# A change to a kernel

A Trainium2 kernel in raw Bass. Each change is traced through the code before it is run; then its result is given, and at the end why.

## The inputs

From the reference program:

~~~python
kernel_name = 'mk_xattn_ffn_d4_seqx_r4_09db22'
~~~

The reference program's inputs, by name, type and shape:

~~~text
x: float32 [4, 512, 256]
ctx_1024: float32 [4, 64, 256]
L0_xattn_Wq: float32 [256, 256]
L0_xattn_bq: float32 [256]
L0_xattn_Wkv: float32 [256, 512]
L0_xattn_bkv: float32 [512]
L0_xattn_Wo: float32 [256, 256]
L0_xattn_bo: float32 [256]
L0_ffn_router_w: float32 [256, 8]
L0_ffn_gate_proj: float32 [8, 256, 704]
L0_ffn_up_proj: float32 [8, 256, 704]
L0_ffn_down_proj: float32 [8, 704, 256]
L1_xattn_fm_w: float32 [16, 16]
L1_xattn_fm_b: float32 [16]
L1_xattn_fc_w: float32 [256, 512]
L1_xattn_fc_b: float32 [256]
L1_ffn_w_ln1: float32 [256]
L1_ffn_w_ln2: float32 [256]
L1_ffn_W_kvd: float32 [256, 64]
L1_ffn_W_qd: float32 [256, 64]
L1_ffn_W_ku: float32 [64, 128]
L1_ffn_W_qu: float32 [64, 128]
L1_ffn_W_vu: float32 [64, 256]
L1_ffn_W_ropeq: float32 [64, 128]
L1_ffn_W_ropek: float32 [256, 128]
L1_ffn_W_o: float32 [256, 256]
L1_ffn_Wg_s: float32 [256, 256]
L1_ffn_Wu_s: float32 [256, 256]
L1_ffn_Wd_s: float32 [256, 256]
L1_ffn_Wg_r: float32 [7, 256, 256]
L1_ffn_Wu_r: float32 [7, 256, 256]
L1_ffn_Wd_r: float32 [7, 256, 256]
L1_ffn_W_router: float32 [256, 7]
L1_ffn_routing_bias: float32 [7]
L2_ffn_w_gate: float32 [704, 256]
L2_ffn_w_up: float32 [704, 256]
L2_ffn_w_down: float32 [256, 704]
L3_xattn_w_q: float32 [256, 256]
L3_xattn_b_q: float32 [256]
L3_xattn_w_k: float32 [256, 256]
L3_xattn_b_k: float32 [256]
L3_xattn_w_v: float32 [256, 256]
L3_xattn_b_v: float32 [256]
L3_xattn_w_o: float32 [256, 256]
L3_xattn_b_o: float32 [256]
L3_ffn_Wg: float32 [256, 8]
L3_ffn_W1: float32 [8, 256, 512]
L3_ffn_W2: float32 [8, 256, 512]
L3_ffn_W3: float32 [8, 512, 256]
~~~

## The kernel

This version passes the check below. Parts that the changes do not touch are left out, as marked.

~~~python
from contextlib import ExitStack
import numpy as np
import concourse.bass as bass
from concourse import mybir
ALU = mybir.AluOpType
ACT = mybir.ActivationFunctionType
F32 = mybir.dt.float32
BF16 = mybir.dt.bfloat16
I32 = mybir.dt.int32
U32 = mybir.dt.uint32
AX_X = mybir.AxisListType.X
P = 128
B, S, D = 4, 512, 256
T = B * S // P
TB = S // P
# ... lines 16 to 22 left out
NE = 8
TOP = 2
LN_EPS, RMS_EPS, L2_EPS = 1e-5, 1e-5, 1e-12
ROUTED = (TOP * B * S + NE * (P - 1)) // P
SLOTS = ROUTED * P
# ... lines 28 to 30 left out
def _constants():
    p = np.arange(P)
    parts = {
        "ident": np.eye(P),
        "before": (p[:, None] < p[None, :]),
        "ones": np.ones((P, P)),
        "causal": np.where(p[:, None] >= p[None, :], 0.0, NEG),
        "head8": (p[:, None] // HD == np.arange(HC)[None, :]),
        "head4": (p[:, None] % (P // 2) // HD == np.arange(HC // 2)[None, :]),
        "parity": (p[:, None] // L == np.arange(2)[None, :]),
        "iota8": np.tile(np.arange(NE), (P, 1)),
        "full": np.tile(np.arange(T) * P, (P, 1)),
# ... lines 43 to 49 stand in the diff
    r = p // H
    inv = np.float32(1.0) / np.float32(10000.0) ** (np.arange(0, HH, 2, dtype=np.float32) / np.float32(HH))
    freqs = np.arange(S, dtype=np.float32)[None, :] * inv[r % (HH // 2)][:, None].astype(np.float32)
    parts["cos"] = np.cos(freqs)
    parts["sin"] = np.sin(freqs)
    at = 0
    for k, v in parts.items():
        CONST[k] = (at, at + v.shape[1])
        at += v.shape[1]
    return np.concatenate([np.asarray(v, np.float32) for v in parts.values()], axis=1)
def positive(n):
    return not isinstance(n, int) or n > 0
# ... lines 62 to 74 left out
def bcast(ap, axis, n):
    ap = ap.unsqueeze(axis)
    shape = list(ap.shape)
    shape[axis] = n
    return ap.broadcast_to(shape)
# ... lines 80 to 83 left out
def build(nc, ctx, ins, out):
    def sb(name, shape, dt=F32):
        return ctx.enter_context(nc.sbuf_tensor(name, shape, dt))
    consts = sb("consts", [P, ins["consts"].shape[1]])
    def const(k):
        return consts[:, CONST[k][0]:CONST[k][1]]
    ident, ones = const("ident"), const("ones")
    x = sb("x", [P, T, D])
    inner = sb("inner", [P, T, D])
    xn = sb("xn", [P, T, D])
    xnT = sb("xnT", [P, KC, T * P])
    ctx_tok = sb("ctx_tok", [L, B, D])
    ctxT = sb("ctxT", [P, KC, B, L])
    ctxT2 = sb("ctxT2", [P, KC, B, 2, L])
    st6 = sb("stats", [P, T, 6])
    ident_h = sb("ident_h", [P, P], BF16)
# ... lines 100 to 107 stand in the diff
    rows_got = [pool_sem(f"rows_got{r}") for r in range(RING)]
    rows_out = [pool_sem(f"rows_out{j}") for j in range(2)]
    blocks_before = [0, 0]
    class Small:
        pass
    w = Small()
    loads = []
# ... lines 115 to 151 left out
    with ExitStack() as st:
        sem = Semaphores(nc, st, "p")
        loaded, made, tr_done, tr_copied, prep = (sem(n) for n in (
# ... lines 155 to 158 left out
        with nc.Block() as block:
# ... lines 160 to 173 left out
            def _(dve):
                dve.wait_ge(loaded, 16 * FIRST)
                nc.vector.tensor_tensor(w.fm[:].rearrange("p (h d) -> p h d", d=HD), bcast(fm_rows[:], 1, HC),
                                        bcast(const("head8"), 2, HD), ALU.mult).then_inc(made, 1)
                nc.vector.tensor_copy(ident_h[:], ident).then_inc(prep, 1)
                nc.vector.tensor_copy(causal_h[:], const("causal")).then_inc(prep, 1)
                nc.vector.tensor_copy(before_h[:], const("before")).then_inc(prep, 1)
# ... lines 181 to 198 left out
    def normalise(tag, x, xn, rms_weight=None, router=None, stats=None, stats_of_xn=None, arriving=None):
        with ExitStack() as st:
            sem = Semaphores(nc, st, tag)
            tmp = lambda n, s: st.enter_context(nc.sbuf_tensor(f"{tag}_{n}", s, F32))
            stats_done, step, rooted, xn_ready, turned, copied = (sem(n) for n in (
# ... lines 204 to 208 left out
            if router is not None:
                lp, wr, E = router
                lt = [st.enter_context(nc.psum_tensor(f"{tag}_lt{j}", [E, S], F32)) for j in range(2)]
                lts = st.enter_context(nc.sbuf_tensor(f"{tag}_lts", [E, B, S], F32))
                lt_made, lt_copied = sem("lt_made"), sem("lt_copied")
# ... lines 214 to 298 left out
    def cross_attention(tag, wq, wk, wv, wo, bq, bk, bv, bo, features=False, loads=()):
# ... lines 300 to 304 left out
        with ExitStack() as st:
            sem = Semaphores(nc, st, tag)
            tmp = lambda n, s: st.enter_context(nc.sbuf_tensor(f"{tag}_{n}", s, F32))
            ps = lambda n, s: st.enter_context(nc.psum_tensor(f"{tag}_{n}", s, F32))
# ... lines 309 to 312 left out
            qb, yb = ps("qb", [P, 4, P]), ps("yb", [P, D])
# ... lines 314 to 316 left out
            k_made, k_done, k_spread, v_made, v_done, v_exp, v_spread = (sem(n) for n in (
                "kmade", "kdone", "kspread", "vmade", "vdone", "vexp", "vspread"))
            with nc.Block() as block:
# ... lines 320 to 341 left out
                def _(act):
                    if features:
                        act.wait_ge(k_made, 1)
                        for c in range(KC):
                            nc.scalar.activation(kT[:, 2 * c:2 * c + 2].rearrange("p g b l -> p (g b l)"), ob[c][:], ACT.Exp,
                                                 bias=w.fmb_signs[:, 0:1]).then_inc(k_done, 1)
# ... lines 348 to 357 left out
                def _(dve):
# ... lines 359 to 364 left out
                    for b in range(B):
                        dve.wait_ge(v_made, b + 1)
                        src = sc[b // 2][:, b % 2, 0:D]
                        if features:
                            nc.vector.tensor_tensor(vz[:, b, :].rearrange("p (h d) -> p h d", d=HD),
                                                    src.rearrange("p (h d) -> p h d", d=HD),
                                                    bcast(w.fmb_row[:], 1, H), ALU.add).then_inc(v_done, 1)
# ... lines 372 to 398 left out
            q_made, q_done, sc_made, max_done, less_done, exp_done, sum_done, rec_done, pt_made, pt_half, o_made, \
                o_done, ot_made, ot_done, y_made, added = (sem(n) for n in (
# ... lines 401 to 403 left out
            with nc.Block() as block:
# ... lines 405 to 484 left out
                def _(act):
                    def queries(t, j):
                        act.wait_ge(q_made, t + 1)
                        if features:
                            nc.scalar.activation(qT[:, j], qb[:], ACT.Exp, bias=w.fmb_signs[:, 0:1]).then_inc(q_done, 1)
# ... lines 490 to 527 left out
                def _(dve):
                    def less_maximum(t, j):
# ... lines 530 to 533 left out
                        nc.vector.tensor_tensor(pr[j][:], s3, bcast(mx[:], 2, L), ALU.subtract).then_inc(less_done, 1)
# ... lines 535 to 539 left out
                    def divide(t, j):
                        dve.wait_ge(rec_done, t + 1)
                        dve.wait_ge(o_made, t + 1)
                        nc.vector.tensor_tensor(ho[:], ob[j][:].rearrange("p (h d) -> p h d", d=VD),
                                                bcast(rs[j][:], 2, VD), ALU.mult).then_inc(o_done, 1)
                    def add(t):
                        dve.wait_ge(y_made, t + 1)
                        nc.vector.tensor_tensor(x[:, t, :], yb[:], x[:, t, :], ALU.add).then_inc(added, 1)
# ... lines 548 to 575 left out
    def latent_attention(tag, x):
# ... lines 577 to 579 left out
        with ExitStack() as st:
            sem = Semaphores(nc, st, tag)
            tmp = lambda n, s: st.enter_context(nc.sbuf_tensor(f"{tag}_{n}", s, F32))
            ps = lambda n, s: st.enter_context(nc.psum_tensor(f"{tag}_{n}", s, F32))
            stack = [st.enter_context(nc.sbuf_tensor(f"{tag}_stack_{n}", [P, 2 * HC, S], BF16)) for n in "kq"]
            parts = nc.dram_tensor(f"{tag}_parts", [2, PARTS, B, HD, H, S], BF16, kind="Internal").ap()
            stack_in = sem("stack_in")
# ... lines 587 to 603 left out
            with ExitStack() as s2:
                sem2 = Semaphores(nc, s2, f"{tag}p")
                ps2 = lambda n, s: s2.enter_context(nc.psum_tensor(f"{tag}p_{n}", s, F32))
# ... lines 607 to 614 left out
                lp = [ps2(f"lp{n}", [P, S]) for n in range(2)]
# ... lines 616 to 621 left out
                with nc.Block() as block:
                    @block.tensor
                    def _(pe):
# ... lines 625 to 630 left out
                        def tokens_products(b):
# ... lines 632 to 637 left out
                            for n, wd in ((0, w.kvd), (1, w.qd)):
                                from_tokens(lp[n][0:LAT, :], lambda k: wd[:, k, :], b).then_inc(lat_made, 1)
                        def latent_products(b):
# ... lines 641 to 645 left out
                            for n, wu in ((0, w.ku), (1, w.qu)):
                                from_latent(lp[n][:], wu[:], n).then_inc(plain_made, 1)
# ... lines 648 to 660 left out
                    def _(act):
                        with act.Fori(0, B) as b:
                            for n in range(2):
                                act.wait_ge(lat_made, b * 2 + n + 1)
                                nc.scalar.copy(lat[n][:], lp[n][0:LAT, :]).then_inc(lat_done, 1)
# ... lines 666 to 669 left out
                    def _(dve):
                        def rotate(b):
                            dve.wait_ge(kx_made, b + 1)
                            nc.vector.tensor_tensor(t1[0], pa[0][:], const("cos"), ALU.mult).then_inc(cos_k, 1)
                            dve.wait_ge(kr_made, b + 1)
                            nc.vector.tensor_tensor(t2[0], pr_[0][:], const("sin"), ALU.mult).then_inc(sin_k, 1)
                            dve.wait_ge(qx_made, b + 1)
                            nc.vector.tensor_tensor(t1[1], pa[1][:], const("cos"), ALU.mult).then_inc(cos_q, 1)
                            dve.wait_ge(qr_made, b + 1)
                            nc.vector.tensor_tensor(t2[1], pr_[1][:], const("sin"), ALU.mult).then_inc(sin_q, 1)
                        def split_parts(b, kind):
# ... lines 681 to 683 left out
                            for n in range(2):
# ... lines 685 to 688 left out
                                dve.wait_ge(stored[n][kind], 16 * (b + 1))
# ... lines 690 to 717 left out
                    def _(sp):
                        for n in range(2):
                            for kind in range(2):
                                sp.sem_inc(stored[n][kind], 16)
                        rows = parts.rearrange("n t b (k d) h s -> n (b k) (d h) t s", k=2)
                        for o in range(B * 2):
# ... lines 724 to 726 left out
                            if o == 3:
                                for n in range(2):
                                    for kind in range(2):
                                        sp.wait_ge(stored[n][kind], 32)
                                load_stacks(sp, 0)
                        for n in range(2):
                            for kind in range(2):
                                sp.wait_ge(stored[n][kind], 16 * (B + 1))
# ... lines 735 to 738 left out
            with ExitStack() as s2:
                sem2 = Semaphores(nc, s2, f"{tag}a")
                ps2 = lambda n, s: s2.enter_context(nc.psum_tensor(f"{tag}a_{n}", s, F32))
# ... lines 742 to 752 left out
                sc_made, max_done, exp_done, rec_done, scaled, t_made, even_copied, odd_copied, cleared, v_laid, v_used, \
                    y_copied = (sem2(n) for n in (
                        "sc", "max", "exp", "rec", "scaled", "t", "tce", "tco", "clr", "vl", "vu", "y"))
                HEADS, CHUNKS = B * H, B * KC
                with nc.Block() as block:
# ... lines 758 to 791 left out
                    def _(act):
                        def probabilities(n):
                            for m, q in enumerate(reversed(range(TB))):
                                act.wait_ge(max_done, n * TB + m + 1)
                                nc.scalar.activation(pr[:, n & 1, of_query[q]], sc[q][:, 0:(q + 1) * P], ACT.Exp,
                                                     bias=nm[:, q:q + 1], accum_out=sums[:, n & 1, q:q + 1]).then_inc(exp_done, 1)
# ... lines 798 to 805 left out
                        def copy_outputs(o, at):
                            act.wait_ge(v_used, o * HC + HC + 2)
                            nc.scalar.copy(yT[:, at[0], at[1]], ob[:]).then_inc(y_copied, 1)
# ... lines 809 to 847 left out
                    def _(pe):
# ... lines 849 to 881 left out
                        pe.sem_inc(y_copied, 1)
# ... lines 883 to 885 left out
                        with pe.Fori(0, CHUNKS - 1) as o:
                            for h in range(HC):
# ... lines 888 to 890 left out
                                if h == 0:
                                    pe.wait_ge(y_copied, o + 1)
                                values(n - 1, h)
                        for n in range((CHUNKS - 1) * HC + 1, HEADS):
# ... lines 895 to 897 left out
                            if n == (CHUNKS - 1) * HC + 1:
                                pe.wait_ge(y_copied, CHUNKS)
# ... lines 900 to 902 left out
    def project_tokens(tag, yT, wo, x):
        with ExitStack() as st:
            sem = Semaphores(nc, st, tag)
            BANKS = 4
            op = [st.enter_context(nc.psum_tensor(f"{tag}_op{j}", [P, D], F32)) for j in range(BANKS)]
            made, added = sem("made"), sem("added")
# ... lines 909 to 928 left out
    def experts(tag, layer, x, wr, w_gate, w_up, w_down, F, rms_weight=None, shared=None, bias=None, outer=None,
                beside=None):
        E = NE - 1 if shared else NE
        NB = ROUTED
        into = x if outer is None else outer
        assert NB % 2 == 1
        with ExitStack() as st:
            tmp = lambda n, s, dt=F32: st.enter_context(nc.sbuf_tensor(f"{tag}_{n}", s, dt))
            wt = [tmp(f"wt{k}", [P, T]) for k in range(TOP)]
# ... lines 938 to 954 stand in the diff
                with nc.Block() as block:
                    if beside is not None:
                        @block.tensor
                        def _(pe):
                            beside.turn(pe)
                        @block.scalar
                        def _(act):
                            beside.copy(act)
                    @block.gpsimd
# ... lines 964 to 976 stand in the diff
                    def _(dve):
                        for n in range(T * TOP):
# ... lines 979 to 989 stand in the diff
                        nc.vector.bn_stats(st6[:, T - 1, :], into[:, T - 1, :])
    def shared_expert(tag, w_gate, w_up, w_down, F, into):
        FC = F // P
        with ExitStack() as st:
            sem = Semaphores(nc, st, tag)
            tmp = lambda n, s: st.enter_context(nc.sbuf_tensor(f"{tag}_{n}", s, F32))
            ps = lambda n, s: st.enter_context(nc.psum_tensor(f"{tag}_{n}", s, F32))
            wg, wu, wd = tmp("wg", [P, KC, F]), tmp("wu", [P, KC, F]), tmp("wd", [P, FC, D])
            sg, hT = tmp("sg", [P, FC, S]), [tmp(f"hT{j}", [P, FC, S]) for j in range(2)]
            gp, up, yp = ps("gp", [P, FC, S]), ps("up", [P, FC, S]), [ps(f"yp{j}", [P, 2, D]) for j in range(2)]
            loaded, gate_made, up_made, sg_done, h_done, y_made, added = (sem(n) for n in (
                "loaded", "gate", "up", "sg", "h", "y", "added"))
            with nc.Block() as block:
                @block.sync
                def _(sp):
                    for dst, src in ((wg, w_gate), (wu, w_up), (wd, w_down)):
                        sp.dma_start(dst[:], src.rearrange("(k p) n -> p k n", p=P)).then_inc(loaded, 16)
                @block.tensor
                def _(pe):
                    def product(wm, dst, b, done):
                        for f in range(FC):
                            for k in range(KC):
                                last = nc.tensor.matmul(dst[:, f, :], wm[:, k, f * P:(f + 1) * P], xnT[:, k, b * S:(b + 1) * S],
# ... lines 1013 to 1049 left out
                def _(dve):
# ... lines 1051 to 1057 left out
                        last.then_inc(h_done, 1)
                    def add(b):
                        for g in range(2):
                            dve.wait_ge(y_made, b * 2 + g + 1)
                            tiles = slice(b * TB + g * 2, b * TB + g * 2 + 2)
                            nc.vector.tensor_tensor(into[:, tiles, :], yp[g][:], into[:, tiles, :], ALU.add).then_inc(added, 1)
                    hidden(0)
                    for b in range(1, B):
# ... lines 1066 to 1072 stand in the diff
            tmp = lambda n, s, dt=F32: st.enter_context(nc.sbuf_tensor(f"{tag}r_{n}", s, dt))
            ps = lambda n, s: st.enter_context(nc.psum_tensor(f"{tag}r_{n}", s, F32))
            lg, lb = tmp("lg", [P, T, NE]), tmp("lb", [P, T, NE])
            m8, i8, i8f = tmp("m8", [P, T, 8]), tmp("i8", [P, T, 8], U32), tmp("i8f", [P, T, 8])
            oh = [tmp(f"oh{k}", [P, T, NE]) for k in range(TOP)]
            both, base, pick = tmp("both", [P, T, NE], BF16), tmp("base", [P, T, NE]), [tmp(f"pick{k}", [P, T, NE]) for k in range(TOP)]
            sf = [tmp(f"sf{k}", [P, T]) for k in range(TOP)]
            cnt, over, nb, part, first = tmp("cnt", [P, NE]), tmp("over", [P, NE, T]), tmp("nb", [P, NE]), \
                tmp("part", [P, NE, NE]), tmp("first", [P, NE])
            past, own = tmp("past", [P, ROUTED, NE - 1]), tmp("own", [P, ROUTED])
            diff, tot = tmp("diff", [P, T]), tmp("tot", [P, T])
            rank, count = ps("rank", [P, T, NE]), ps("count", [P, NE])
            place_i, place, at_i, at = ([tmp(f"{n}{k}", [P, T], dt) for k in range(TOP)] for n, dt in (
                ("place_i", U32), ("place", F32), ("at_i", U32), ("at", F32)))
            place_hot = [tmp(f"place_hot{k}", [P, T, P], BF16) for k in range(TOP)]
# ... lines 1088 to 1093 stand in the diff
                "lgd", "prob", "max", "idx", "step", "rank", "count", "wt"))
            with nc.Block() as block:
                @block.tensor
                def _(pe):
                    pe.wait_ge(step, 4)
                    nc.tensor.matmul(rank[:], before_h[:], both[:], start=True, stop=False)
                    for t in range(T - 1):
                        last = nc.tensor.matmul(rank[:, t + 1:T, :], ones_h[:], bcast(both[:, t, :], 1, T - 1 - t), start=False,
# ... lines 1102 to 1106 left out
                    pe.wait_ge(hot, 3 * TOP)
                    for t in range(T):
                        for k in range(TOP):
                            last = nc.tensor.matmul(found[:], place_hot[k][:, t, :], numbers[k][:, t, :, :],
                                                    start=(t + k == 0), stop=(t == T - 1 and k == TOP - 1))
                    last.then_inc(token_made, 1)
                @block.sync
                def _(sp):
                    sp.dma_start(x_rows.rearrange("(t p) d -> p t d", p=P), xn[:]).then_inc(sent, 16)
                    sp.wait_ge(sent, 16)
                @block.gpsimd
                def _(pool):
                    if outer is not None:
# ... lines 1120 to 1126 stand in the diff
                    if bias is not None:
                        act.wait_ge(lg_done, 2)
                        nc.scalar.activation(lg[:, :, 0:E], lb[:, :, 0:E], ACT.Sigmoid).then_inc(prob_done, 1)
                    else:
                        act.wait_ge(weighed, 1)
                        for k in range(TOP):
                            nc.scalar.activation(wt[k][:], diff[:], ACT.Sigmoid, scale=(1.0, -1.0)[k]).then_inc(weighed, 1)
                @block.vector
                def _(dve):
                    if E < NE:
                        nc.vector.memset(lg[:], NEG).then_inc(lg_done, 1)
                    if bias is not None:
                        nc.vector.tensor_tensor(lb[:, :, 0:E], lp[:, :, 0:E], bcast(bias[:], 1, T), ALU.add).then_inc(lg_done, 1)
                        dve.wait_ge(prob_done, 1)
                    else:
                        nc.vector.tensor_copy(lg[:], lp[:]).then_inc(lg_done, 1)
# ... lines 1143 to 1151 left out
                    for k in range(TOP):
                        nc.vector.tensor_tensor(oh[k][:], bcast(i8f[:, :, k], 2, NE), bcast(const("iota8"), 1, T),
                                                ALU.is_equal).then_inc(step, 1)
                    dve.wait_ge(step, 3)
                    nc.vector.tensor_tensor(both[:], oh[0][:], oh[1][:], ALU.add).then_inc(step, 1)
                    if bias is None:
# ... lines 1158 to 1168 left out
                    nc.vector.tensor_tensor(over[:], bcast(cnt[:], 2, T), bcast(const("full"), 1, NE), ALU.is_gt).then_inc(step, 1)
# ... lines 1170 to 1183 left out
                    nc.vector.tensor_tensor(past[:, 0:NB, 0:E - 1], bcast(const("iotab")[:, 0:NB], 2, E - 1),
                                            bcast(first[:, 1:E], 1, NB), ALU.is_ge).then_inc(step, 1)
                    dve.wait_ge(step, 13)
                    for k in range(TOP):
                        nc.vector.tensor_reduce(sf[k][:], pick[k][:], AX_X, ALU.add).then_inc(step, 1)
                    dve.wait_ge(step, 14)
                    nc.vector.tensor_reduce(own[:, 0:NB], past[:, 0:NB, 0:E - 1], AX_X, ALU.add).then_inc(step, 1)
                    dve.wait_ge(step, 16)
                    for k in range(TOP):
                        nc.vector.tensor_copy(slot[k][:], sf[k][:]).then_inc(step, 1)
                    dve.wait_ge(step, 17)
                    nc.vector.tensor_copy(owner[:, 0:NB], own[:, 0:NB]).then_inc(step, 1)
                    dve.wait_ge(step, 19)
                    for k in range(TOP):
                        nc.vector.tensor_scalar(place_i[k][:], slot[k][:], P - 1, None, ALU.bitwise_and).then_inc(step, 1)
                    for k in range(TOP):
                        nc.vector.tensor_scalar(at_i[k][:], slot[k][:], P.bit_length() - 1, None, ALU.logical_shift_right)\
                            .then_inc(step, 1)
                    dve.wait_ge(step, 22)
                    for k in range(TOP):
                        nc.vector.tensor_copy(place[k][:], place_i[k][:]).then_inc(step, 1)
                    dve.wait_ge(step, 24)
                    for k in range(TOP):
                        nc.vector.tensor_copy(at[k][:], at_i[k][:]).then_inc(step, 1)
                    dve.wait_ge(step, 28)
                    for k in range(TOP):
                        nc.vector.tensor_tensor(at_hot[k][:], bcast(at[k][:], 2, ROUTED), bcast(const("iotab"), 1, T),
                                                ALU.is_equal).then_inc(step, 1)
                    for k in range(TOP):
                        nc.vector.tensor_tensor(place_hot[k][:], bcast(place[k][:], 2, P), bcast(const("iota128"), 1, T),
                                                ALU.is_equal).then_inc(hot, 1)
                    dve.wait_ge(step, 30)
                    for k in range(TOP):
# ... lines 1217 to 1229 stand in the diff
        FULL = F // P
        LEFT = F % P
        PIECES = [(slice(0, P), slice(0, FULL))] + ([(slice(0, F % P), slice(FULL, FC))] if F % P else [])
        with ExitStack() as st:
            sem = Semaphores(nc, st, f"{tag}b")
            tmp = lambda n, s: st.enter_context(nc.sbuf_tensor(f"{tag}b_{n}", s, F32))
            ps = lambda n, s: st.enter_context(nc.psum_tensor(f"{tag}b_{n}", s, F32))
            xb = [tmp(f"xb{j}", [P, D]) for j in range(2)]
            wgu = [tmp(f"wgu{j}", [P, KC, 2 * F]) for j in range(2)]
            wd = [tmp(f"wd{j}", [P, FC, D]) for j in range(2)]
            sg = tmp("sg", [P, FC, P])
            xT, hT, yb = ([tmp(f"{n}{j}", m) for j in range(2)] for n, m in (
                ("xT", [P, KC, P]), ("hT", [P, FC, P]), ("yb", [P, D])))
# ... lines 1243 to 1250 stand in the diff
            blocks_before[1] += NB // 2
            x_turned, x_copied, gate_made, up_made, sg_done, h_done, y_made, y_copied = (
                sem(n) for n in ("xt", "xc", "gate", "up", "sg", "h", "ymade", "yc"))
            DN = 16 if F % P == 0 else 32
            with nc.Block() as block:
                @block.sync
                def _(sp):
                    def expert(n):
                        return sp.value_load(owner[0:1, bass.ds(n, 1)], min_val=0, max_val=experts_n - 1)
                    def load_gate_up(e, j):
                        for at, m in ((0, w_gate), (F, w_up)):
                            sp.dma_start(wgu[j][:, :, at:at + F], m[e].rearrange("(k p) f -> p k f", p=P)).then_inc(gu_in[j], 16)
                    def load_down(e, j):
                        sp.dma_start(wd[j][:, 0:FULL, :],
                                     w_down[e, 0:FULL * P, :].rearrange("(f p) d -> p f d", p=P)).then_inc(d_in[j], 16)
                        if F % P:
                            sp.dma_start(wd[j][0:F % P, FULL, :], w_down[e, FULL * P:F, :]).then_inc(d_in[j], 16)
                    def step(n, j, gate_up=True):
                        if gate_up:
                            e = expert(n + 2)
                            sp.wait_ge(up_made, n + 2)
                            load_gate_up(e, j)
# ... lines 1273 to 1283 stand in the diff
                    load_gate_up(e, 0)
                    load_down(e, 0)
                    load_gate_up(expert(1), 1)
                    step(0, 0)
                    with sp.Fori(0, (NB - 3) // 2) as i:
# ... lines 1289 to 1296 stand in the diff
                def _(pool):
                    def pick(n, j):
                        nc.gpsimd.tensor_copy(index[j][:], token[:, bass.ds(n, 1)]).then_inc(index_ready, 1)
# ... lines 1300 to 1321 stand in the diff
                        pe.wait_ge(rows_in[j], 16 * before[j] + 16 * count)
                        for k in range(KC):
                            last = nc.tensor.transpose(xp[:, k, :], xb[j][:, k * P:(k + 1) * P], ident)
                        last.then_inc(x_turned, 1)
                    def product(at, chunks, dst, j, done):
                        for f in range(chunks):
                            for k in range(KC):
# ... lines 1329 to 1331 left out
                    def gate(n, j, count):
                        pe.wait_ge(x_copied, n + 1)
                        pe.wait_ge(gu_in[j], 32 * count)
                        if positive(n):
                            pe.wait_ge(h_done if LEFT else sg_done, n)
                        product(0, FC, gp, j, gate_made)
                    def up_product(n, j):
                        if positive(n):
                            pe.wait_ge(h_done, n)
                        product(F + LEFT, FULL, up, j, up_made)
                    def down(n, j, count):
                        pe.wait_ge(d_in[j], DN * count)
                        pe.wait_ge(y_copied, n + 1)
# ... lines 1345 to 1379 left out
                def _(dve):
# ... lines 1381 to 1390 left out
                    def copy_out(n, j, count):
                        dve.wait_ge(y_made, n + 2)
                        if positive(count):
                            dve.wait_ge(rows_out[j], 16 * before[j] + 16 * count)
                        nc.vector.tensor_copy(yb[j][:], yp[:]).then_inc(y_copied, 1)
# ... lines 1396 to 1410 left out
    def nearest_context(tag):
        with ExitStack() as st:
            sem = Semaphores(nc, st, tag)
            tmp = lambda n, s, dt=F32: st.enter_context(nc.sbuf_tensor(f"{tag}_{n}", s, dt))
            ps = lambda n, s: st.enter_context(nc.psum_tensor(f"{tag}_{n}", s, F32))
# ... lines 1416 to 1425 left out
            squared, summed, rooted, step, c_turned, c_copied, sim_made, scaled, max_done, idx_done, num_done, \
                hot, hot_turned, hot_copied, picked, added = (sem(n) for n in (
                    "sq", "sum", "root", "step", "ct", "cc", "sim", "sc", "max", "idx", "num", "hot", "ht", "hc", "p", "added"))
            with nc.Block() as block:
# ... lines 1430 to 1448 left out
                def _(dve):
# ... lines 1450 to 1458 left out
                    nc.vector.tensor_tensor(cn[:], ctx_tok[:], bcast(ric[:], 2, D), ALU.mult).then_inc(step, 1)
# ... lines 1460 to 1470 left out
                    for b in range(B):
                        tiles = slice(b * TB, (b + 1) * TB)
# ... lines 1473 to 1482 left out
                        nc.vector.tensor_copy(i8f[:, tiles], i8[:, tiles, 0]).then_inc(num_done, 1)
                        dve.wait_ge(num_done, b + 1)
                        nc.vector.tensor_tensor(oh[:, tiles, :], bcast(const("iota64"), 1, TB), bcast(i8f[:, tiles], 2, L),
                                                ALU.is_equal).then_inc(hot, 1)
# ... lines 1487 to 1524 left out
    def quantise(dve, jobs, done, base):
# ... lines 1526 to 1528 left out
        for dst, src, n, (am, sc, rc, a, mg), result, before in jobs:
# ... lines 1530 to 1533 left out
        for am, sc, rc, a, mg, src, dst, result, before in parts:
            nc.vector.tensor_reduce(am, src, AX_X, ALU.max, apply_absolute_value=True).then_inc(done, 1)
        for j, (am, sc, rc, a, mg, src, dst, result, before) in enumerate(parts):
            after(j, 1)
            nc.vector.tensor_scalar(rc, am, SIXTH_UP, 1e-12, ALU.mult, ALU.max).then_inc(done, 1)
        for am, sc, rc, a, mg, src, dst, result, before in parts:
# ... lines 1540 to 1542 left out
        for j, (am, sc, rc, a, mg, src, dst, result, before) in enumerate(parts):
            after(j, 2)
            nc.vector.reciprocal(rc, rc).then_inc(done, 1)
        for j, (am, sc, rc, a, mg, src, dst, result, before) in enumerate(parts):
            after(j, 4)
            nc.vector.tensor_tensor(v3(a), src, bcast(rc, 2, FP4_BLOCK), ALU.mult).then_inc(done, 1)
        for j, (am, sc, rc, a, mg, src, dst, result, before) in enumerate(parts):
            after(j, 5)
            nc.vector.tensor_scalar(mg.bitcast(U32), a.bitcast(U32), EXPONENT, None, ALU.bitwise_and).then_inc(done, 1)
        for j, (am, sc, rc, a, mg, src, dst, result, before) in enumerate(parts):
            after(j, 6)
            nc.vector.tensor_scalar(mg, mg, 1.0, HALVES_OF_ONE, ALU.max, ALU.mult).then_inc(done, 1)
        for j, (am, sc, rc, a, mg, src, dst, result, before) in enumerate(parts):
            after(j, 7)
            nc.vector.tensor_tensor(a, a, mg, ALU.add).then_inc(done, 1)
        for j, (am, sc, rc, a, mg, src, dst, result, before) in enumerate(parts):
            after(j, 8)
            nc.vector.tensor_tensor(a, a, mg, ALU.subtract).then_inc(done, 1)
        for j, (am, sc, rc, a, mg, src, dst, result, before) in enumerate(parts):
            if before is None:
                after(j, 9)
                nc.vector.tensor_tensor(dst, v3(a), bcast(sc, 2, FP4_BLOCK), ALU.mult).then_inc(result, 1)
    def scale_rounded(pool, job, steps, count, free):
        dst, src, n, (am, sc, rc, a, mg), result, before = job
# ... lines 1567 to 1570 left out
        nc.gpsimd.tensor_tensor(v3(dst), v3(a[:, 0:n]), bcast(sc[:, 0:n // FP4_BLOCK], 2, FP4_BLOCK), ALU.mult).then_inc(result, 1)
    def quantise_buffers(tmp, n):
        return [tmp(f"q{n}_{k}", [P, n if k > 2 else n // FP4_BLOCK]) for k in range(5)]
    class Fp4Weights:
# ... lines 1575 to 1579 left out
        def begin(self, st, matrices):
            tag = f"{self.tag}{matrices[0]}"
            self.matrices = matrices
            sem = Semaphores(nc, st, tag)
# ... lines 1584 to 1587 left out
            self.cleared, self.loaded, self.steps, self.quantised, self.turned, self.copied = (
                sem(n) for n in ("clr", "ld", "q", "qd", "t", "tc"))
# ... lines 1590 to 1603 left out
        def load(self, sp):
            F, FULL = self.F, self.FULL
# ... lines 1606 to 1608 left out
            for m in padded:
# ... lines 1610 to 1612 left out
                sp.dma_start(self.rows[m][0:F % P, FULL, :], ins[name][FULL * P:F, :]).then_inc(self.loaded, 16)
# ... lines 1614 to 1621 left out
        def turn(self, pe):
            for n, (m, parts, dst) in enumerate(self.stage_jobs()):
                pe.wait_ge(self.quantised, self.matrices.index(m) + 1)
# ... lines 1625 to 1642 left out
    def fp4_feed_forward(tag, F, weights):
# ... lines 1644 to 1646 left out
        with ExitStack() as st:
            sem = Semaphores(nc, st, tag)
            tmp = lambda n, s: st.enter_context(nc.sbuf_tensor(f"{tag}_{n}", s, F32))
            ps = lambda n, s: st.enter_context(nc.psum_tensor(f"{tag}_{n}", s, F32))
# ... lines 1651 to 1658 left out
            x_steps, h_steps, both_steps, x_quant, x_turned, x_copied, gate_made, up_made, sg_done, h_done, h_quant, \
                h_turned, h_copied, y_made, added = (sem(n) for n in (
# ... lines 1661 to 1799 left out
    stages = [
# ... lines 1801 to 1807 left out
        lambda: experts("e1", 1, inner, w.router[1], *(ins[f"L1_ffn_W{m}_r"] for m in "gud"), 256, w.ln2[:],
                         shared=[ins[f"L1_ffn_W{m}_s"] for m in "gud"],
                         bias=w.rbias, outer=x, beside=(fp4_weights, (2,))),
# ... lines 1811 to 1837 left out
    up = a.pop("L0_ffn_up_proj")
# ... lines 1839 to 1856 left out
~~~

## The check

Each version is built for the chip and then run in the instruction-level simulator with its race detector on. The run must end, and the outputs must be finite and agree with the reference within bounds. A version can fail by a data race, a semaphore race, a deadlock, NaN or inf, wrong values, a read of memory that it has not written, or a refusal by the build. The simulator fills memory that was never written with NaN and refuses most reads of bytes that still belong to an earlier tile.

## Change 1, to the kernel above

~~~diff
--- before.py
+++ after.py
@@ -43,7 +43,7 @@
         "iotab": np.tile(np.arange(ROUTED), (P, 1)),
         "tri8": np.tile((np.arange(NE)[None, :] < np.arange(NE)[:, None]).ravel(), (P, 1)),
         "iota128": np.tile(np.arange(P), (P, 1)),
-        "tiles": np.tile(np.arange(T), (P, 1)),
+        "tiles": np.tile(np.arange(TOP * T) + 1, (P, 1)),
         "place": p[:, None],
         "iota64": np.tile(np.arange(L), (P, 1)),
     }
@@ -100,8 +100,8 @@
     causal_h = sb("causal_h", [P, P], BF16)
     before_h, ones_h = sb("before_h", [P, P], BF16), sb("ones_h", [P, P], BF16)
     x_rows = nc.dram_tensor("x_rows", [B * S, D], F32, kind="Internal").ap()
-    y_slots = nc.dram_tensor("y_slots", [SLOTS, D], F32, kind="Internal").ap()
-    RING = 16
+    y_rows = nc.dram_tensor("y_rows", [P + TOP * B * S, D], F32, kind="Internal").ap()
+    RING, RING_TILES = 4, 4
     pool_sem = lambda n: ctx.enter_context(nc.semaphore(n))
     weights_loaded = [ctx.enter_context(nc.semaphore(f"weights_loaded{n}")) for n in range(2)]
     rows_in = [pool_sem(f"rows_in{j}") for j in range(2)]
@@ -938,17 +938,20 @@
             slot = [tmp(f"slot{k}", [P, T], U32) for k in range(TOP)]
             owner = tmp("owner", [P, ROUTED], I32)
             token = tmp("token", [P, ROUTED], U32)
+            target = tmp("target", [P, ROUTED], U32)
             with ExitStack() as s2:
                 lp = s2.enter_context(nc.psum_tensor(f"{tag}_lp", [P, T, NE], F32))
                 normalise(f"{tag}n", x, xn, rms_weight, (lp, wr, E), st6)
-                route(tag, lp, E, wt, slot, owner, token, bias, x, outer)
+                route(tag, lp, E, wt, slot, owner, token, target, bias, x, outer)
             if shared:
                 shared_expert(f"{tag}s", *shared, F, into)
-            blocks(tag, w_gate, w_up, w_down, F, NB, E, owner, token)
+            blocks(tag, w_gate, w_up, w_down, F, NB, E, owner, token, target)
             with ExitStack() as s2:
                 sem = Semaphores(nc, s2, tag)
-                got = s2.enter_context(nc.sbuf_tensor(f"{tag}_got", [P, RING, D], F32))
+                got = s2.enter_context(nc.sbuf_tensor(f"{tag}_got", [P, RING, RING_TILES, D], F32))
                 used = sem("used")
+                LOADS = T * TOP // RING_TILES
+                by_token = y_rows[P:].rearrange("(k t p) d -> k p t d", k=TOP, p=P)
                 if beside is not None:
                     beside, matrices = beside
                     beside.begin(s2, matrices)
@@ -964,13 +967,14 @@
                     def _(pool):
                         if beside is not None:
                             beside.clear(pool)
-                        for n in range(T * TOP):
-                            if n >= RING:
-                                pool.wait_ge(used, n - RING + 1)
-                            pool.indirect_dma_start(got[:, n % RING, :], None, y_slots[0:NB * P, :], bass.IndirectOffsetOnAxis(
-                                ap=slot[n % TOP][:, n // TOP:n // TOP + 1], axis=0)).then_inc(rows_got[n % RING], 16)
                     @block.sync
                     def _(sp):
+                        for n in range(LOADS):
+                            if n >= RING:
+                                sp.wait_ge(used, (n - RING) // TOP * TOP * RING_TILES + (RING_TILES - 1) * TOP + n % TOP + 1)
+                            c, k = n // TOP, n % TOP
+                            sp.dma_start(got[:, n % RING, :, :], by_token[k, :, c * RING_TILES:(c + 1) * RING_TILES, :])\
+                                .then_inc(rows_got[n % RING], 16)
                         if beside is not None:
                             beside.load(sp)
                     @block.vector
@@ -979,11 +983,12 @@
                             t, k = n // TOP, n % TOP
                             if beside is not None and n % 8 == 0 and n // 8 < len(matrices):
                                 beside.round(dve, n // 8)
-                            dve.wait_ge(rows_got[n % RING], 16 * (layer * T * TOP // RING + n // RING + 1))
+                            load = t // RING_TILES * TOP + k
+                            dve.wait_ge(rows_got[load % RING], 16 * (layer * LOADS // RING + load // RING + 1))
                             if n:
                                 dve.wait_ge(used, n)
-                            nc.vector.scalar_tensor_tensor(into[:, t, :], got[:, n % RING, :], wt[k][:, t:t + 1], into[:, t, :],
-                                                           ALU.mult, ALU.add).then_inc(used, 1)
+                            nc.vector.scalar_tensor_tensor(into[:, t, :], got[:, load % RING, t % RING_TILES, :], wt[k][:, t:t + 1],
+                                                           into[:, t, :], ALU.mult, ALU.add).then_inc(used, 1)
                             if k == TOP - 1 and t:
                                 nc.vector.bn_stats(st6[:, t - 1, :], into[:, t - 1, :])
                         dve.wait_ge(used, T * TOP)
@@ -1066,7 +1071,7 @@
                         hidden(b)
                         add(b - 1)
                     add(B - 1)
-    def route(tag, lp, E, wt, slot, owner, token, bias, x, outer):
+    def route(tag, lp, E, wt, slot, owner, token, target, bias, x, outer):
         NB = ROUTED
         with ExitStack() as st:
             sem = Semaphores(nc, st, f"{tag}r")
@@ -1088,6 +1093,7 @@
             at_hot = [tmp(f"at_hot{k}", [P, T, ROUTED]) for k in range(TOP)]
             numbers = [tmp(f"numbers{k}", [P, T, 2, ROUTED], BF16) for k in range(TOP)]
             token_p, token_f = tmp("token_p", [P, ROUTED]), tmp("token_f", [P, ROUTED])
+            token_i, spare_row, target_f = tmp("token_i", [P, ROUTED], U32), tmp("spare_row", [P, ROUTED]), tmp("target_f", [P, ROUTED])
             found = ps("found", [P, 2, ROUTED])
             sent, hot, token_made = sem("sent"), sem("hot"), sem("token")
             lg_done, prob_done, max_done, idx_done, step, ranked, counted, weighed = (sem(n) for n in (
@@ -1120,7 +1126,8 @@
                         nc.gpsimd.tensor_tensor(outer[:], outer[:], x[:], ALU.add)
                     pool.wait_ge(step, 30)
                     for k in range(TOP):
-                        nc.gpsimd.tensor_tensor(numbers[k][:, :, 0, :], at_hot[k][:], bcast(const("tiles"), 2, ROUTED), ALU.mult)\
+                        nc.gpsimd.tensor_tensor(numbers[k][:, :, 0, :], at_hot[k][:],
+                                                bcast(const("tiles")[:, k * T:(k + 1) * T], 2, ROUTED), ALU.mult)\
                             .then_inc(hot, 1)
                 @block.scalar
                 def _(act):
@@ -1217,13 +1224,21 @@
                         nc.vector.tensor_scalar(numbers[k][:, :, 1, :], at_hot[k][:], const("place"), None, ALU.mult)\
                             .then_inc(hot, 1)
                     dve.wait_ge(token_made, 1)
-                    nc.vector.tensor_copy(token_p[:], found[:, 1, :]).then_inc(step, 1)
+                    nc.vector.tensor_scalar(token_p[:], found[:, 1, :], float(B * S - P), None, ALU.add).then_inc(step, 1)
+                    nc.vector.tensor_scalar(spare_row[:], found[:, 0, :], 0.0, const("place"), ALU.is_equal, ALU.mult)\
+                        .then_inc(step, 1)
                     dve.wait_ge(step, 31)
                     nc.vector.scalar_tensor_tensor(token_f[:], found[:, 0, :], float(P), token_p[:], ALU.mult, ALU.add)\
                         .then_inc(step, 1)
-                    dve.wait_ge(step, 32)
-                    nc.vector.tensor_copy(token[:], token_f[:])
-    def blocks(tag, w_gate, w_up, w_down, F, NB, experts_n, owner, token):
+                    dve.wait_ge(step, 33)
+                    nc.vector.tensor_copy(token_i[:], token_f[:]).then_inc(step, 1)
+                    nc.vector.scalar_tensor_tensor(target_f[:], token_f[:], float(P - B * S), spare_row[:], ALU.add, ALU.add)\
+                        .then_inc(step, 1)
+                    dve.wait_ge(step, 34)
+                    nc.vector.tensor_scalar(token[:], token_i[:], B * S - 1, None, ALU.bitwise_and)
+                    dve.wait_ge(step, 35)
+                    nc.vector.tensor_copy(target[:], target_f[:])
+    def blocks(tag, w_gate, w_up, w_down, F, NB, experts_n, owner, token, target):
         assert F % P in (0, P // 2)
         FC = -(-F // P)
         FW = [min(P, F - f * P) for f in range(FC)]
@@ -1243,8 +1258,9 @@
             gp, up = ps("gp", [P, -(-FC // 4) * 4, P]), ps("up", [P, -(-FC // 4) * 4, P])
             xp, yp = ps("xp", [P, KC, P]), ps("yp", [P, D])
             index = [st.enter_context(nc.sbuf_tensor(f"{tag}b_index{j}", [P, 1], U32)) for j in range(2)]
+            row = [st.enter_context(nc.sbuf_tensor(f"{tag}b_row{j}", [P, 1], U32)) for j in range(2)]
             spare = tmp("spare", [P, 1])
-            index_ready = sem("index")
+            index_ready, row_ready = sem("index"), sem("row")
             gu_in, d_in = ([sem(f"{n}{j}") for j in range(2)] for n in ("guin", "din"))
             before = list(blocks_before)
             blocks_before[0] += NB // 2 + 1
@@ -1273,11 +1289,6 @@
                         e = expert(n + 1)
                         sp.wait_ge(y_made, n + 1)
                         load_down(e, 1 - j)
-                        if positive(n):
-                            store(n - 1, 1 - j)
-                    def store(n, j):
-                        sp.wait_ge(y_copied, n + 2)
-                        sp.dma_start(y_slots.rearrange("(n p) d -> n p d", p=P)[n], yb[j][:]).then_inc(rows_out[j], 16)
                     for used in (x_turned, up_made, y_made, y_copied):
                         sp.sem_inc(used, 1)
                     e = expert(0)
@@ -1289,8 +1300,6 @@
                         for j in (1, 0):
                             step(i * 2 + 2 - j, j)
                     step(NB - 2, 1, gate_up=False)
-                    for n in (NB - 2, NB - 1):
-                        store(n, n % 2)
                     sp.wait_ge(rows_out[0], 16 * (before[0] + NB // 2 + 1))
                     sp.wait_ge(rows_out[1], 16 * (before[1] + NB // 2))
                 @block.gpsimd
@@ -1300,22 +1309,33 @@
                     def fetch(j):
                         pool.indirect_dma_start(xb[j][:], None, x_rows, bass.IndirectOffsetOnAxis(ap=index[j][:], axis=0))\
                             .then_inc(rows_in[j], 16)
+                    def send(n, j):
+                        pool.wait_ge(y_copied, n + 2)
+                        nc.gpsimd.tensor_copy(row[j][:], target[:, bass.ds(n, 1)]).then_inc(row_ready, 1)
+                        pool.wait_ge(row_ready, n + 1)
+                        nc.gpsimd.tensor_tensor(spare[:], const("place"), const("place"), ALU.add)
+                        pool.indirect_dma_start(y_rows, bass.IndirectOffsetOnAxis(ap=row[j][:], axis=0), yb[j][:], None)\
+                            .then_inc(rows_out[j], 16)
                     def step(n, j):
                         pool.wait_ge(x_turned, n + 3)
                         pick(n + 3, 1 - j)
                         pool.wait_ge(index_ready, n + 4)
                         nc.gpsimd.tensor_tensor(spare[:], const("place"), const("place"), ALU.add)
                         fetch(1 - j)
+                        send(n, j)
                     for n in range(4):
                         if n >= 2:
                             pool.wait_ge(x_turned, n)
                         pick(n, n % 2)
                         pool.wait_ge(index_ready, n + 1)
                         fetch(n % 2)
+                    send(0, 0)
                     with pool.Fori(0, (NB - 5) // 2) as i:
                         for j in (1, 0):
                             step(i * 2 + 2 - j, j)
                     step(NB - 4, 1)
+                    for n in (NB - 3, NB - 2, NB - 1):
+                        send(n, n % 2)
                 @block.tensor
                 def _(pe):
                     def turn_rows(n, j, count):
~~~

### Trace

1. Inventory, in diff order.
   - `tiles` widens from 16 to 32 columns, valued 1..32.
   - `y_slots` becomes `y_rows` [4224, 256]. `RING` drops from 16 to 4, with `RING_TILES` 4.
   - `experts` gains `target`, and `got` becomes [P,4,4,D].
   - The combine loads move from Pool indirect DMAs to plain sync DMAs, placed ahead of `beside.load(sp)`. DVE's combine indices and waits follow.
   - `route` gains `token_i`, `spare_row`, `target_f` and step values 33 to 35. Pool slices `tiles`.
   - `blocks` gains `row`, `row_ready` and Pool `send`, and sync's `store` is removed.

2. Row numbers. ROUTED = 5112//128 = 39. For a filled slot, `found[:,0]` = 16k+t+1 and `found[:,1]` = p. Then `token_p` = p+1920 and `token_f` = 128(16k+t+1)+1920+p = 2048+2048k+128t+p. Masking with 2047 gives 128t+p, the token. `target_f` = `token_f`-1920 = 128+2048k+128t+p, at most 4223, which is in range. An empty slot gives `token_f` 1920, token 1920, and target 0+p through `spare_row`. BF16 holds 1..32 exactly. Values are right, and targets within one scatter are distinct.

3. Step counts. `at_hot` ends at 30; `token_p` is 31, `spare_row` 32, `token_f` 33, `token_i` 34, `target_f` 35. `wait_ge(step, 31)` covers `token_p`, because VectorE's queue is strict FIFO. `wait_ge(step, 33)` covers `token_f` and `spare_row`; 34 covers `token_i`; 35 covers `target_f`. Each new DVE instruction takes at most one PSUM tensor, and the bit operation is on U32, the form already used for `place_i`. Both `numbers` halves still raise `hot` to 6.

4. Pool `send`. It issues n = 0, then 1..34 from 17 trips of two, then 35, then 36, 37, 38: 39 sends, with `row_ready` reaching n+1 each time. `wait_ge(y_copied, n + 2)` follows sync's initial increment of 1, so it means copy n is done.
   Can `row[j]` be overwritten under send n-2? `copy_out` first runs `dve.wait_ge(rows_out[j], 16 * before[j] + 16 * count)`, so y_copied n+2 implies that send n-2 landed. The callers giving `count` are left out; the totals 20 and 19 agree with sync's closing waits.

5. Do sends overlap on spare rows? Send n and n+1 use different `rows_out` semaphores, and copy n+1 waits only for send n-1. If blocks n and n+1 are both empty at place p, both write `y_rows[p]`. The Trainium skill says that DMAs on one engine or queue are not ordered by it. Unused trailing blocks would be entirely empty, so this write-write overlap is possible on data that leaves two of them. Nothing reads rows 0..127, so values are unaffected. It stays open as a possible race.

6. Waits that left with `store`: sync's y_copied waits. `load_down` is still guarded by `sp.wait_ge(y_made, n + 1)`, and the rows_out waits before block end remain, so the scatters land before the combine. Pool now fetches block n+3 after send n-1; PE's exact order is left out, so no cycle can be shown here.

7. Combine arithmetic. LOADS = 32//4 = 8. At n=4 sync waits for used ≥ 0+6+0+1 = 7; load 0's last reader is t=3, k=0, the seventh combine. At n=5 it is 8; at n=6, 15 (t=7, k=0); at n=7, 16. `rows_got` takes two increments per layer, and DVE expects 16*(2*layer + load//4 + 1). `y_rows[P:]` as "(k t p) d" matches the targets, and every (token, choice) row is written. `got` stays 16 KiB per partition. The slot reuse is sound.

8. New neighbour on sync: `beside.load(sp)` now follows the loop. Formerly the sync block held only that call. For `e1`, `beside=(fp4_weights, (2,))`, so `matrices` has length 1.
   On sync: loads 0..3 issue, then load 4 executes `wait_ge(used, 7)`. `used` is a fresh semaphore and DVE's combine is its only printed incrementer.
   On DVE: at n=0, `n % 8 == 0 and n // 8 < len(matrices)` is 0 < 1, so `beside.round(dve, 0)` comes before the first `scalar_tensor_tensor`, hence before any `used` increment.

9. Does `round(dve, 0)` depend on `beside.load`? `load` fills `self.rows[m]` by sync DMA and raises `self.loaded`; `turn` on PE waits for `self.quantised`. Rounding therefore comes between them and has to consume those rows. The body of `round` is left out, so its wait on `loaded` is not visible, but the data need is: without such a wait the earlier version would have read rows still arriving and could not have passed. No other printed call loads matrix 2 before this, since `begin` creates fresh semaphores and sync's `load` is called only here.

10. The cycle: DVE stays in round 0 at `used` = 0, waiting for `loaded`. Sync stays at load 4, waiting for `used` ≥ 7, with the loads that raise `loaded` queued behind it. Loads 0..3 landing does not help, because DVE has not reached its `rows_got` wait. Pool's `beside.clear` and the beside work on PE and ScalarE cannot raise `used`. In the old order Pool held the ring waits, so sync reached `beside.load` at once.

11. Weighing. Routing, the scatter and the ring counts hold. The spare-row overlap depends on schedule and data, and on how the detector treats scatters. The sync/DVE cycle holds on every schedule of `e1`'s combine, and a cycle could be found before any run. The forecast is a deadlock, with the race on spare rows as second possibility.

Verdict before the run: it deadlocks (chance of passing: 6 in 100).

### Result

The version failed with a data race.

~~~text
RaceCondition: Single-core race (core 0)
WRITE(y_rows) without proper synchronization with prior op WRITE(y_rows) that updates rows_out0 to 304, but this WRITE only waited on rows_out0 >= 288. Both are SDMA packets (numbered per (queue, engine) ring, over the whole run, in the order their producers registered them): prior is packet #75 on SWDGE queue 0 (qPoolDynamic) engine 0; current is packet #76 on SWDGE queue 0 (qPoolDynamic) engine 0: same ring (engine 0), but no packet from #75 up to (not including) #76 carries DMB or WB, and a bit on the later packet itself orders nothing before it. Remedy: DMB or WB on the earlier packet (or  [cut]
Prior Instruction I-1731 :  PL DMACopy out=[dt.float32@y_rows_set:[[256, 4224], [1, 256]]] in=[dt.float32@e0b_yb0_set:[[256, 128], [1, 256]], dt.uint32@e0b_row0_set:[[1, 128], [1, 1]], R[Pool_last_index_1729]] queue=qPoolDynamic mode=Copy oob_is_err=True cce_op=AluOpType.bypass single_packet=False ant_dge_precooked=False  update:S[rows_out0]+=16
Current Instruction I-1738 :  PL DMACopy out=[dt.float32@y_rows_set:[[256, 4224], [1, 256]]] in=[dt.float32@e0b_yb1_set:[[256, 128], [1, 256]], dt.uint32@e0b_row1_set:[[1, 128], [1, 1]], R[Pool_last_index_1736]] queue=qPoolDynamic mode=Copy oob_is_err=True cce_op=AluOpType.bypass single_packet=False ant_dge_precooked=False  update:S[rows_out1]+=16
~~~

## Trying a fix

Step 5 found it: in `e0b`, `rows_out0` 304 = 16·19 is send 36, 288 covers only send 34, and the current write is send 37 from `yb1`. Empty slots need a row per block. Steps 8 to 10's sync cycle is mended too.

~~~diff
--- before.py
+++ after.py
@@ -101,5 +101,5 @@
     before_h, ones_h = sb("before_h", [P, P], BF16), sb("ones_h", [P, P], BF16)
     x_rows = nc.dram_tensor("x_rows", [B * S, D], F32, kind="Internal").ap()
-    y_rows = nc.dram_tensor("y_rows", [P + TOP * B * S, D], F32, kind="Internal").ap()
+    y_rows = nc.dram_tensor("y_rows", [SLOTS + TOP * B * S, D], F32, kind="Internal").ap()
     RING, RING_TILES = 4, 4
     pool_sem = lambda n: ctx.enter_context(nc.semaphore(n))
@@ -952,5 +952,5 @@
                 used = sem("used")
                 LOADS = T * TOP // RING_TILES
-                by_token = y_rows[P:].rearrange("(k t p) d -> k p t d", k=TOP, p=P)
+                by_token = y_rows[SLOTS:].rearrange("(k t p) d -> k p t d", k=TOP, p=P)
                 if beside is not None:
                     beside, matrices = beside
@@ -970,4 +970,6 @@
                     @block.sync
                     def _(sp):
+                        if beside is not None:
+                            beside.load(sp)
                         for n in range(LOADS):
                             if n >= RING:
@@ -976,6 +978,4 @@
                             sp.dma_start(got[:, n % RING, :, :], by_token[k, :, c * RING_TILES:(c + 1) * RING_TILES, :])\
                                 .then_inc(rows_got[n % RING], 16)
-                        if beside is not None:
-                            beside.load(sp)
                     @block.vector
                     def _(dve):
@@ -1226,16 +1226,19 @@
                     dve.wait_ge(token_made, 1)
                     nc.vector.tensor_scalar(token_p[:], found[:, 1, :], float(B * S - P), None, ALU.add).then_inc(step, 1)
-                    nc.vector.tensor_scalar(spare_row[:], found[:, 0, :], 0.0, const("place"), ALU.is_equal, ALU.mult)\
+                    nc.vector.tensor_scalar(target_f[:], const("iotab"), float(-P), const("place"), ALU.mult, ALU.add)\
                         .then_inc(step, 1)
                     dve.wait_ge(step, 31)
                     nc.vector.scalar_tensor_tensor(token_f[:], found[:, 0, :], float(P), token_p[:], ALU.mult, ALU.add)\
                         .then_inc(step, 1)
-                    dve.wait_ge(step, 33)
-                    nc.vector.tensor_copy(token_i[:], token_f[:]).then_inc(step, 1)
-                    nc.vector.scalar_tensor_tensor(target_f[:], token_f[:], float(P - B * S), spare_row[:], ALU.add, ALU.add)\
+                    dve.wait_ge(step, 32)
+                    nc.vector.scalar_tensor_tensor(spare_row[:], found[:, 0, :], 0.0, target_f[:], ALU.is_equal, ALU.mult)\
                         .then_inc(step, 1)
                     dve.wait_ge(step, 34)
+                    nc.vector.tensor_copy(token_i[:], token_f[:]).then_inc(step, 1)
+                    nc.vector.scalar_tensor_tensor(target_f[:], token_f[:], float(SLOTS - B * S), spare_row[:], ALU.add, ALU.add)\
+                        .then_inc(step, 1)
+                    dve.wait_ge(step, 35)
                     nc.vector.tensor_scalar(token[:], token_i[:], B * S - 1, None, ALU.bitwise_and)
-                    dve.wait_ge(step, 35)
+                    dve.wait_ge(step, 36)
                     nc.vector.tensor_copy(target[:], target_f[:])
     def blocks(tag, w_gate, w_up, w_down, F, NB, experts_n, owner, token, target):
~~~

An empty slot of block n now targets 4864 - 128n + p, between 0 and 4991; filled slots start at 4992 and end at 9087. No two sends share a row. `target_f` serves first as scratch, and step 34 covers its reading. With `beside.load(sp)` ahead of the ring, DVE's round no longer waits behind load 4. The risk is in left-out bodies, such as waits inside `load`, and in `e1`, which has not yet run. Chance of passing: 85 in 100.

The patched version passed the check.

The patch cures the fault for the check and still lets neighbouring sends be in flight together; it was not run on a chip. It gives up space: `y_rows` grows from 4224 to 9088 rows. "Empty slots need a row per block" is too strong: alternating two sets would do. "No two sends share a row" holds within one layer. Moving `beside.load(sp)` was not tested alone, and its need rests on the left-out `round`.

## Why change 1 failed

The rule is in the message and in the Trainium skill's DMA page: a later write on the same ring is not ordered after an earlier write; a wait on the completion semaphore orders it.

Before the change `store` wrote block n to its own 128 rows of `y_slots`, so two stores in flight needed no order. The message gives the whole of `y_rows` and names no row; that the shared rows are the spare ones follows from the target arithmetic, and the pass with separate spare rows bears it out.

On a chip the overlap by itself should change no result: the failing version's combine reads `y_rows[P:]`, past the shared rows.

On a chip. Only the checker objects to this; by the code and the pages no harm to the result on a chip follows (not run).

The trace in hindsight. Step 5 reached the fault: "copy n+1 waits only for send n-1" and both blocks write `y_rows[p]`. It then left it open as dependent on data, without estimating the data. 4096 assignments fill 32 blocks; with seven or eight experts (the call for `e0` is left out), the partial blocks likely add about half a block each, so about 36 of 39. Several empty trailing blocks were to be expected. That no reader uses those rows does not excuse a write-write race in this check.

Step 11 ranked wrongly. It put the cycle first as certain, but steps 8 to 10 place that cycle in `e1`'s combine, while the scatter already runs in `blocks`, before any combine, and in `e0` before `e1`. Its "depends on schedule and data" is half wrong: the waits leave sends n and n + 1 unordered on every schedule, so the data decides whether their rows coincide. "A cycle could be found before any run" has no support: the raw Bass build is nowhere shown to search for cycles.

The cycle itself was not seen, since the race stopped the program. The patched version lacks it: `beside.load(sp)` stands ahead of the ring loop. Its pass fits the reasoning without proving it.

The counts of 39 sends, the targets up to 4223 and the ring waits recount correctly.

To carry over. When stores that each had rows of their own become scatters with a shared dump region for padding, list which scatters that can be in flight together can name the same dump row and which completion semaphore orders them; this check objects to two unordered writes even if nobody reads the row. Rank faults by where the program meets them first.
